# A change to a kernel

A Trainium2 kernel in Tile. Each change is traced through the code before it is run; then its result is given, and at the end why.

## The inputs

From the reference program:

~~~python
kernel_name = 'mk_gnn_resnorm_d4_gnn_r16_b4ee9a'
~~~

The reference program's inputs, by name, type and shape:

~~~text
x: float32 [6250, 128]
src: int32 [200000]
dst: int32 [200000]
edge_attr_3: float32 [200000, 3]
edge_weight1: float32 [200000, 1]
L0_gnn_t_emb: float32 [128]
L0_gnn_g1: float32 [128]
L0_gnn_bn1: float32 [128]
L0_gnn_W1: float32 [128, 128]
L0_gnn_b1: float32 [128]
L0_gnn_Wt1: float32 [128, 128]
L0_gnn_bt1: float32 [128]
L0_gnn_g2: float32 [128]
L0_gnn_bn2: float32 [128]
L0_gnn_W2: float32 [128, 128]
L0_gnn_b2: float32 [128]
L0_gnn_Wt2: float32 [128, 128]
L0_gnn_bt2: float32 [128]
L1_gnn_W: float32 [128, 128]
L1_gnn_att_src: float32 [4, 32]
L1_gnn_att_dst: float32 [4, 32]
L1_gnn_bias: float32 [128]
L2_gnn_Wq: float32 [128, 128]
L2_gnn_bq: float32 [128]
L2_gnn_Wk: float32 [128, 128]
L2_gnn_bk: float32 [128]
L2_gnn_Wv: float32 [128, 128]
L2_gnn_bv: float32 [128]
L2_gnn_We1: float32 [128, 1]
L2_gnn_be1: float32 [128]
L2_gnn_We2: float32 [8, 128]
L2_gnn_be2: float32 [8]
L2_gnn_Wo: float32 [128, 128]
L2_gnn_bo: float32 [128]
L2_gnn_ln_g: float32 [128]
L2_gnn_ln_b: float32 [128]
L3_gnn_W_msg: float32 [256, 128]
L3_gnn_b_msg: float32 [128]
L3_gnn_W_upd: float32 [256, 128]
L3_gnn_b_upd: float32 [128]
~~~

## The kernel

This version passes the check below. Parts that the changes do not touch are left out, as marked.

~~~python
import math
from contextlib import ExitStack
import concourse.bass as bass
import concourse.tile as tile
from concourse import mybir
from concourse._compat import with_exitstack
from concourse.masks import make_identity
F32 = mybir.dt.float32
I32 = mybir.dt.int32
BF16 = mybir.dt.bfloat16
AF = mybir.ActivationFunctionType
ALU = mybir.AluOpType
AX = mybir.AxisListType
DVE = mybir.EngineType.DVE
# ... lines 15 to 17 left out
P = 128
N = 6250
E = 200000
C = 128
NB = 49
NL = N - (NB - 1) * P
NK = NB + 1
T = 1568
TL = E - (P - 1) * T
G = 4
GE = G * P
NG = (P * T + NK * (GE - 1)) // GE
NC = NG * G
U = 9
M = 2048
QB = M // P
NS = (E + P - 1) // P
SLACK = 1536
DUE = [E * math.sqrt(min(1.0, (b + 1) * P / N)) + SLACK for b in range(NB)]
KEYBIT = 0x40000000
LAST = 8191
NONE = NB * P - 1
# ... lines 40 to 45 stand in the diff
        self.ctx, self.tc, self.nc, self.i, self.out = ctx, tc, tc.nc, ins, out
    def pool(self, stack, name, bufs=1, space=None):
        kw = {} if space is None else {"space": space}
        return stack.enter_context(self.tc.tile_pool(name=name, bufs=bufs, **kw))
    def row(self, pool, ap, n, name):
        t = pool.tile([P, n], F32, name=name)
        self.nc.sync.dma_start(t, bass.AP(tensor=ap.tensor, offset=ap.offset, ap=[[0, P], [1, n]]))
# ... lines 53 to 61 left out
    def weight_t(self, pool, ap, name):
        nc, n = self.nc, ap.shape[0]
        t = pool.tile([P, n], F32, name=name)
        with self.tc.tile_pool(name="wt", bufs=1) as sb, self.tc.tile_pool(name="wtp", bufs=1, space=PSUM) as ps:
# ... lines 66 to 71 left out
    def bc(self, ap, shape):
        return ap.to_broadcast(shape)
    def edges(self, cols, g, u):
        return cols[:, bass.ds((g + u) * G, G)]
    def block(self, table, g, u, engines=(DVE,)):
        return self.nc.values_load(
            table[0:1, bass.ds(g + u, 1)],
            engines=list(engines),
            min_val=0,
# ... lines 81 to 86 stand in the diff
        nc.vector.tensor_copy(st, self.edges(idx, g, u))
        rows = pool.tile([P, G, width], F32, name=name)
        for j in range(G):
            nc.gpsimd.indirect_dma_start(
                out=rows[:, j, :],
                out_offset=None,
                in_=table[:, :],
# ... lines 94 to 96 left out
    def onehot(self, pool, loc, g, u, iota):
        oh = pool.tile([P, G, P], F32, name="oh")
        self.nc.vector.tensor_tensor(
            out=oh,
            in0=self.edges(loc, g, u).unsqueeze(2).to_broadcast([P, G, P]),
            in1=iota[:, None, :].to_broadcast([P, G, P]),
# ... lines 103 to 112 left out
    def to_table(self, table, t):
        self.nc.sync.dma_start(table.rearrange("(b p) d -> p b d", p=P), t)
    def layernorm(self, pool, v, out, gain=None, bias=None):
# ... lines 116 to 131 left out
        if gain is not None:
            nc.vector.tensor_mul(out, out, gain[:, None, :].to_broadcast(shape))
            nc.vector.tensor_add(out, out, bias[:, None, :].to_broadcast(shape))
# ... lines 135 to 154 left out
    def constants(self):
# ... lines 156 to 161 left out
        self.ones = c.tile([P, P], F32, name="ones")
        nc.vector.memset(self.ones, 1.0)
        self.before = c.tile([P, P], F32, name="before")
        self.node = self.pcol()
        nc.vector.tensor_scalar(self.before, self.iota, self.node, None, op0=ALU.is_gt)
# ... lines 167 to 228 left out
    def keys(self, sb, first, second):
# ... lines 230 to 232 left out
        with self.tc.tile_pool(name="ks", bufs=1) as tmp:
# ... lines 234 to 242 left out
    def counts(self, pool, junk, k):
# ... lines 244 to 247 left out
        for b in range(NB):
            nc.scalar.activation(t, k, AF.Sign, bias=self.begins[:, b : b + 1], accum_out=c[:, b + 1 : b + 2])
        return c
    def plan(self, pool, c, table, of):
        nc = self.nc
        begin = pool.tile([P, M // GE], I32, name=of + "_begin")
        blk = pool.tile([P, M // GE], F32, name=of + "_blk")
        fill = pool.tile([P, M // GE], I32, name=of + "_fill")
        with ExitStack() as st:
            tmp = self.pool(st, "pn")
# ... lines 258 to 264 stand in the diff
            nc.vector.tensor_single_scalar(n, n, GE.bit_length() - 1, op=ALU.logical_shift_right)
            nf = tmp.tile([NB, 1], F32, name="pn_nf")
            nc.vector.tensor_copy(nf, n)
            w = tmp.tile([NB, 2], F32, name="pn_w")
            nc.vector.memset(w[:, 0:1], 1.0)
            ln = tmp.tile([NB, 1], F32, name="pn_ln")
            nc.vector.tensor_scalar_mul(ln, pl[:, 0:1], 0.5)
            nc.vector.scalar_tensor_tensor(w[:, 1:2], nf, -float(GE), ln, op0=ALU.mult, op1=ALU.add)
            nc.tensor.matmul(pl[:, 1:2], self.before[:NB, :NB], nf, start=True, stop=False)
            nc.tensor.matmul(pl[:, 1:2], self.ident[:NB, :NB], nf, start=False, stop=True)
            e = tmp.tile([NB, 1], F32, name="pn_e")
            nc.vector.tensor_copy(e, pl[:, 1:2])
            m = tmp.tile([NB, 4 * P], F32, name="pn_m")
            nc.vector.tensor_scalar(m, self.groups4[:NB, :], e, None, op0=ALU.is_ge)
# ... lines 279 to 284 stand in the diff
                nc.tensor.matmul(pp[:, :, q], m[:, q :: k], w, start=True, stop=True)
            nc.vector.tensor_add(begin, self.begin4, pp[:, 1, :])
            nc.vector.tensor_copy(blk, pp[:, 0, :])
            nc.vector.tensor_copy(fill, pp[:, 0, :])
            nc.vector.tensor_scalar(
                fill,
                fill,
# ... lines 292 to 297 left out
    def lateness(self, pool, c):
        nc = self.nc
        late = pool.tile([1, 1], I32, name="late")
        with self.tc.tile_pool(name="lt", bufs=1) as tmp, self.tc.tile_pool(name="ltp", bufs=1, space=PSUM) as ps:
            p = ps.tile([NB, 2], F32, name="lt_ps")
            nc.tensor.matmul(p[:, 0:1], c[:, 1:], self.ones[:, 0:1], start=True, stop=True)
# ... lines 304 to 307 left out
            nc.vector.tensor_scalar(due, due, -2.0 * E, float(P * M - 2 * SLACK), op0=ALU.mult, op1=ALU.add)
            l = tmp.tile([NB, 1], F32, name="lt_l")
            nc.vector.tensor_tensor(out=l, in0=p[:, 0:1], in1=due[:NB, :], op=ALU.is_lt)
            nc.tensor.matmul(p[0:1, 1:2], l, self.ones[:NB, 0:1], start=True, stop=True)
            nc.vector.tensor_copy(late, p[0:1, 1:2])
        return late
    def spread(self, begin, flat, to):
        nc = self.nc
        rows = flat.rearrange("(n o) -> n o", o=1)
        for u in range(M // GE):
            nc.gpsimd.indirect_dma_start(
                out=to[:, u * GE : (u + 1) * GE],
# ... lines 320 to 323 left out
    def filled(self, k, blk, fill):
        nc = self.nc
        q = M // GE
        with self.tc.tile_pool(name="fl", bufs=2) as pool:
            for u in range(q):
# ... lines 329 to 333 left out
                nc.vector.copy_predicated(part, off.bitcast(I32), fill[:, u : u + 1].to_broadcast([P, GE]))
    def sort(self, sb, out, cur, load=None):
# ... lines 336 to 338 left out
        with ExitStack() as st:
            given, nxt = cur, sb.tile([P, M], F32, name="k1")
# ... lines 341 to 343 left out
            if load is not None:
# ... lines 345 to 348 left out
            def step(f, g, cols, d, l, mirror=False):
# ... lines 350 to 352 left out
                if load is not None:
# ... lines 354 to 359 left out
            def turned(f, l, hf):
                out = []
                for a, name in ((f, "turn"), (l, "turn_l")):
# ... lines 363 to 369 left out
                    out.append(p)
                return out
            nc.vector.tensor_scalar(nxt, cur, self.sign, None, op0=ALU.mult)
            cur, nxt = nxt, ca
            for k in range(1, 12):
                for q in range(k - 1, -1, -1):
                    step(cur, nxt, slice(0, M), 1 << q, load, q == k - 1)
                    cur, nxt = nxt, cur
            assert nxt is ca
            nxt = given
            if load is not None:
# ... lines 381 to 383 left out
            for k in range(12, 19):
                j = k - 12
                d = 1 << j
                for hf, cols in enumerate(halves):
                    ps = turned(cur, load, hf)
# ... lines 389 to 391 left out
                    if load is not None:
                        nc.scalar.copy(cl[:, cols], ps[1])
                    if k < 18:
                        pv = p.rearrange("p (m e s d) -> p m e s d", e=2, s=2, d=d)
                        ov = o.rearrange("p (m e d) -> p m e d", e=2, d=d)
                        to = ca[:, cols].rearrange("p (m e s d) -> p m e s d", e=2, s=2, d=d)
                        nc.scalar.activation(ov[:, :, 0, :], pv[:, :, 0, 1, :], AF.Copy, scale=-1.0)
                        nc.scalar.activation(ov[:, :, 1, :], pv[:, :, 1, 1, :], AF.Copy, scale=1.0)
                        if load is not None:
# ... lines 401 to 411 left out
                        self.swap(pv[:, :, 0, 0, :], ov[:, :, 0, :], to[:, :, 0, 0, :], to[:, :, 0, 1, :], w)
                        for s, op in ((0, ALU.min), (1, ALU.max)):
                            nc.vector.scalar_tensor_tensor(
                                to[:, :, 1, s, :], pv[:, :, 1, 0, :], -1.0, ov[:, :, 1, :], op0=ALU.mult, op1=op
                            )
                    else:
# ... lines 418 to 420 left out
                        if load is not None:
# ... lines 422 to 424 left out
                l = None if load is None else cl
# ... lines 426 to 429 left out
                for c in range(0, HM, HM // 2):
                    part = [slice(c, c + HM // 2), slice(HM + c, HM + c + HM // 2)]
                    w = None if load is None else (wk, mk, *(l[:, p] for p in part))
# ... lines 433 to 435 left out
                for hf, cols in enumerate(halves):
# ... lines 437 to 445 left out
                    if load is not None:
                        nc.scalar.copy(load[:, cols], ps[1])
                    ends.append((a, ov))
                for hf, cols in enumerate(halves):
                    a, ov = ends[hf]
                    w = None if load is None else (wk, mk, *self.pairs(load[:, cols], 64))
                    self.swap(a, ov, *self.pairs(nxt[:, cols], 64), w)
                    u, v = nxt, cur
                    for q in range(5, -1, -1):
                        step(u, out if k == 18 and q == 0 else v, cols, 1 << q, load)
                        u, v = v, u
                cur, nxt = u, v
    def places(self, k, to):
        with self.tc.tile_pool(name="pl", bufs=1) as pool:
            self.places_in(pool, k, to)
    def places_in(self, pool, k, to):
# ... lines 462 to 469 left out
        nc.scalar.dma_start(to.rearrange("(p k) e -> p (k e)", p=P), b)
    def ordered(self, ic, oc, st, dram, deg):
# ... lines 472 to 477 left out
        with ExitStack() as s2:
# ... lines 479 to 492 left out
            for a, to in ((k, flat2), (l, flat3)):
                nc.scalar.dma_start(to.rearrange("(p t) -> p t", p=P), a)
# ... lines 495 to 504 left out
    def by_chunk(self, ps, k, to):
        nc = self.nc
        v = to.rearrange("p (r q) -> p q r", q=QB)
# ... lines 508 to 525 left out
    def outgoing(self, c, dram, kl, blk, fill):
# ... lines 527 to 533 left out
        with self.tc.tile_pool(name="oge", bufs=1) as sb, self.tc.tile_pool(name="ogp", bufs=2, space=PSUM) as ps:
# ... lines 535 to 542 left out
    def incoming(self, c, dram, kp, blk, fill):
# ... lines 544 to 548 left out
        same = dram.tile([1 << 18], F32, name="in_same")
        place = dram.tile([M * P // GE, GE], BF16, name="in_place")
        ends = dram.tile([2, M * P // GE], F32, name="in_ends")
        with self.tc.tile_pool(name="ex", bufs=1) as sb, self.tc.tile_pool(name="exp", bufs=2, space=PSUM) as ps:
# ... lines 553 to 576 left out
            for q in range(0, QB, 4):
# ... lines 578 to 580 left out
                nc.scalar.activation(fv[:, q : q + 4, :], p, AF.Identity, scale=-1.0, bias=low)
        return loc, idx, first, flags, same, place, ends
    def adjacency(self, hold, flat, counted):
# ... lines 584 to 589 left out
        def scatter(c0, c1):
            for q in range(c0, c1):
# ... lines 592 to 597 left out
                tc.declare_no_dep(d.ins, group="adj", reason="each pair has a place of its own")
                tc.declare_no_dep(d.ins, group="strips", reason="strips of blocks whose pairs are all sent")
                tc.add_to_no_dep_group("adj", d.ins)
        top = ExitStack()
        sc = self.pool(top, "sk")
        kx = sc.tile([P, M + 2], F32, name="kx")
        key = sc.tile([P, P * QB], F32, name="key")
        with ExitStack() as st:
# ... lines 606 to 608 left out
            with ExitStack() as s2:
# ... lines 610 to 627 left out
                run = sb.tile([P, M], F32, name="run")
                cnt = sb.tile([P, M], F32, name="cnt")
                nc.vector.tensor_mul(cnt, ne[:, :M], pos)
                nc.vector.tensor_tensor_scan(run, cnt, cnt, 0.0, op0=ALU.max, op1=ALU.max)
                ps = self.pool(s2, "srp", 1, PSUM)
                pr = ps.tile([1, P], F32, name="pr")
                nc.tensor.transpose(pr, run[:, M - 1 : M], self.ident)
# ... lines 635 to 638 left out
                nc.vector.tensor_tensor_scan(rr[:, 1:], pr, nil, 0.0, op0=ALU.max, op1=ALU.max)
# ... lines 640 to 643 left out
                nc.vector.scalar_tensor_tensor(run, run, carry, pos, op0=ALU.max, op1=ALU.subtract)
                nc.vector.scalar_tensor_tensor(cnt, run, -1.0, ne[:, 1:], op0=ALU.add, op1=ALU.mult)
# ... lines 646 to 648 left out
                for q in range(0, QB, 4):
                    for a, to, eng in ((kx[:, 1:], keyv, "v"), (cnt, numv, "a")):
# ... lines 651 to 653 left out
                        if eng == "v":
                            nc.vector.tensor_copy(to[:, q : q + 4, :], p)
                        else:
                            nc.scalar.activation(to[:, q : q + 4, :], p, AF.Copy, scale=-1.0)
            with ExitStack() as s2:
# ... lines 659 to 663 left out
                for r0, r1 in ((0, 14), (14, 50), (50, P)):
# ... lines 665 to 669 left out
                    t1 = sb.tile([P, n], I32, name="t1")
                    nc.vector.tensor_scalar(
                        t1, k, P - 1, 13, op0=ALU.bitwise_and, op1=ALU.logical_shift_left
# ... lines 673 to 677 left out
                    nc.vector.scalar_tensor_tensor(
                        t1, k, 63 << 20 | 63 << 7, t1, op0=ALU.bitwise_and, op1=ALU.bitwise_or
                    )
                    a = adr[:, c0:c1]
                    nc.vector.tensor_tensor(out=a, in0=t1, in1=t2, op=ALU.bitwise_or)
# ... lines 683 to 690 left out
        top.close()
        return cnts, scatter
    def degrees(self, deg):
        nc, i = self.nc, self.i
        nc.vector.memset(deg, 0.0)
        with ExitStack() as st:
# ... lines 697 to 710 left out
            for q in range(0, T, W):
                m = sb.tile([P, NB, W], BF16, name="dg_m", bufs=2)
                shape = [P, NB, W]
                nc.vector.tensor_tensor(
                    out=m,
                    in0=b[:, None, q : q + W].to_broadcast(shape),
                    in1=it[:, :NB].unsqueeze(2).to_broadcast(shape),
                    op=ALU.is_equal,
                )
                for k in range(0, W, K):
                    oh = mk.tile([P, K, P], BF16, name="dg_oh")
                    shape = [P, K, P]
                    nc.vector.tensor_tensor(
                        out=oh,
                        in0=l[:, q + k : q + k + K].unsqueeze(2).to_broadcast(shape),
                        in1=it[:, None, :].to_broadcast(shape),
# ... lines 727 to 757 left out
    def normalized(self, pool, v, out, gain=None, bias=None):
# ... lines 759 to 768 left out
        if gain is not None:
            nc.vector.tensor_mul(out, out, gain)
            nc.vector.tensor_add(out, out, bias)
    def projection(self, sb, ps, v, weight, take):
        nc = self.nc
        held = {}
# ... lines 775 to 784 left out
    def layer0(self, x, deg, front, rest):
        nc, i = self.nc, self.i
        with ExitStack() as st:
# ... lines 788 to 796 left out
            for n in ("1", "2"):
# ... lines 798 to 801 left out
                with ExitStack() as s2:
                    cs = self.pool(s2, "l0c")
                    wt = self.weight(cs, i["L0_gnn_Wt" + n], "wt")
# ... lines 805 to 808 left out
                    nc.tensor.matmul(pt, t_col.to_broadcast([P, P]), wt, start=True, stop=True)
                    nc.vector.tensor_add(shift, shift, pt)
                par.append((w, gain, bn, shift))
# ... lines 812 to 846 left out
            r = nc.values_load(
                late[0:1, 0:1],
                min_val=0,
                max_val=NB,
                skip_runtime_bounds_check_because="it is a count of blocks",
            )
            with self.tc.If(r < 1) as early:
# ... lines 854 to 859 left out
    def layer1_front(self, pool):
        nc, i = self.nc, self.i
        H, D = 4, 34
# ... lines 863 to 865 left out
        def begin(st):
# ... lines 867 to 880 left out
            def take(b, p):
                t = kept[b % 3]
                nc.scalar.copy(t[:, :, :F], p.rearrange("p (h d) -> p h d", h=H))
                nc.vector.tensor_mul(tmp, both, p[:, None, :].to_broadcast([P, 2, C]))
# ... lines 885 to 899 left out
    def layer1(self, x, deg, edges):
        nc, i = self.nc, self.i
        H, D = 4, 34
        F = D - 2
        BG = 9
        BC, BH = BG * G, BG * H
        table, loc, idx, first, flags, same, place, ends = edges
        with ExitStack() as st:
# ... lines 908 to 914 left out
            with ExitStack() as s2:
# ... lines 916 to 930 left out
                nc.vector.scalar_tensor_tensor(gsel, gsel, 0.0, gs2, op0=ALU.is_ge, op1=ALU.mult)
                hst = cs.tile([H, BH], F32, name="hst")
                with self.tc.tile_pool(name="l1s", bufs=1, space=PSUM) as ps:
                    p = ps.tile([H, BH], F32, name="hst_ps")
                    nc.tensor.transpose(p, hsel, self.ident[:BH, :BH])
                    nc.vector.tensor_copy(hst, p)
                ev = cs.tile([H, 2, NG], F32, name="ev")
                nc.sync.dma_start(
                    ev, bass.AP(tensor=ends.tensor, offset=ends.offset, ap=[[0, H], [M * P // GE, 2], [1, NG]])
                )
                run = cs.tile([H, BG + 1], F32, name="run0")
                nc.vector.memset(run, -BIG)
                gp = self.pool(s2, "l1g", 3)
                wk = self.pool(s2, "l1w", 3)
                bp = self.pool(s2, "l1b", 2)
                ps = self.pool(s2, "l1p", 2, PSUM)
                p1 = self.pool(s2, "l1q", 1, PSUM)
                near = p1.tile([P, 512], F32, name="near")
                iota = near[:, :P]
                nc.vector.tensor_copy(iota, self.iota)
                def fetch(t):
                    got = gp.tile([P, BC, H * D], F32, name="at_rows")
                    pe = ps.tile([P, 2, 512], F32, name="pe", bufs=1)
                    HC = BC // 2
                    for u in range(BG):
                        g = t * BG + u
                        for j in range(G):
                            c = g * G + j
                            nc.gpsimd.indirect_dma_start(
                                out=got[:, u * G + j, :],
                                out_offset=None,
                                in_=rows[:, :],
                                in_offset=bass.IndirectOffsetOnAxis(ap=idx[:, c : c + 1], axis=0),
                            )
                        lr = wk.tile([P, GE], BF16, name="lr")
                        nc.sync.dma_start(lr, place[g : g + 1, :].to_broadcast([P, GE]))
                        oht = wk.tile([P, GE], BF16, name="oht")
                        nc.vector.tensor_scalar(oht, lr, self.node, None, op0=ALU.is_equal)
                        take = wk.tile([P, 3 * 2 * H], BF16, name="take")
                        blk = self.block(table, g, 0)
                        nc.vector.tensor_copy(take, tab_f[:, bass.ds(blk * (3 * 2 * H), 3 * 2 * H)])
                        for j in range(G):
                            nc.tensor.matmul(
                                pe[:, (u * G + j) // HC, (u * G + j) % HC * 24 :][:, :24], oht[:, j * P : (j + 1) * P], take, start=True, stop=True
                            )
                    to = bp.tile([P, BC, 2 * H], F32, name="to")
                    tv = to.rearrange("p (b c) k -> p b c k", b=2)
                    pv = pe[:, :, : HC * 24].rearrange("p b (c k) -> p b c k", k=24)
                    nc.vector.tensor_copy(tv, pv[:, :, :, : 2 * H])
                    nc.vector.tensor_add(tv, tv, pv[:, :, :, 2 * H : 4 * H])
                    nc.vector.tensor_add(tv, tv, pv[:, :, :, 4 * H :])
                    return got, to.rearrange("p (u j) (k h) -> p k j u h", j=G, k=2)
                def greatest(t, got, to):
                    nonlocal run
                    g0 = t * BG
                    fl = bp.tile([BH, GE + 1], F32, name="fl")
                    sm = bp.tile([BH, GE], F32, name="sm")
                    for d, s, n in ((fl, flags, GE + 1), (sm, same, GE)):
                        for u in range(BG):
                            nc.sync.dma_start(
                                d[u * H : (u + 1) * H, :],
                                bass.AP(tensor=s.tensor, offset=s.offset + (g0 + u) * GE, ap=[[0, H], [1, n]]),
                            )
                    c0 = g0 * G
                    score = got.rearrange("p (u j) (h d) -> p j u h d", j=G, d=D)[:, :, :, :, D - 1]
                    fs = first[:, c0 : c0 + BC].rearrange("p (u j) -> p j u", j=G)
                    sc = bp.tile([P, G, BG, H], F32, name="sc")
                    nc.vector.tensor_add(sc, to[:, 1], fs.unsqueeze(3).to_broadcast([P, G, BG, H]))
                    nc.vector.tensor_max(sc, sc, score)
# ... lines 1000 to 1004 left out
                    m1 = bp.tile([BH, GE], F32, name="m1")
                    nc.vector.tensor_tensor_scan(m1, fl[:, :GE], pt, -BIG, op0=ALU.add, op1=ALU.max)
                    dl = bp.tile([BH, BG], F32, name="dl")
# ... lines 1008 to 1010 left out
                    nxt = bp.tile([H, BG + 1], F32, name="run")
                    nc.vector.tensor_copy(nxt[:, 0:1], run[:, BG : BG + 1])
                    nc.vector.tensor_tensor_scan(
                        nxt[:, 1:], ev[:, 0, g0 : g0 + BG], ch[:H, :BG], run[:, BG : BG + 1], op0=ALU.add, op1=ALU.max
                    )
                    run = nxt
                    ci = bp.tile([H, BG], F32, name="ci")
                    nc.vector.tensor_add(ci, nxt[:, :BG], ev[:, 1, g0 : g0 + BG])
                    m2 = bp.tile([BH, GE], F32, name="m2")
# ... lines 1020 to 1024 left out
                    cin = bp.tile([BH, 1], F32, name="cin")
                    nc.vector.tensor_reduce(out=cin, in_=dl, axis=AX.X, op=ALU.add)
                    nc.tensor.transpose(ch[0:1, 4 * BG : 4 * BG + BH], cin, self.ident[:BH, :BH])
                    old = bp.tile([1, BH], F32, name="old")
                    nc.scalar.copy(old, ch[0:1, 4 * BG : 4 * BG + BH])
# ... lines 1030 to 1033 left out
                    return pm.rearrange("p j (u h) -> p j u h", h=H), old
                def weights(t, got, to, top, old):
                    shape = [P, G, BG, H]
                    c0 = t * BC
                    gv = got.rearrange("p (u j) (h d) -> p j u h d", j=G, d=D)
                    z = bp.tile([P, 3, G, BG, H], F32, name="z")
                    nc.vector.tensor_add(z[:, 0], gv[:, :, :, :, D - 1], to[:, 0])
                    nc.vector.tensor_add(z[:, 1], to[:, 1], to[:, 0])
                    nc.vector.tensor_add(z[:, 2], top, to[:, 0])
                    fo = bp.tile([1, BH], F32, name="fo")
                    fv = fo.rearrange("p (u h) -> p u h", h=H)
                    nc.vector.tensor_add(fv, old.rearrange("p (u h) -> p u h", h=H), to[0:1, 0, 0])
                    zf = z.rearrange("p k j u h -> p (k j u h)")
                    nc.vector.scalar_tensor_tensor(zf, zf, 0.2, zf, op0=ALU.mult, op1=ALU.max)
                    nc.vector.scalar_tensor_tensor(fo, fo, 0.2, fo, op0=ALU.mult, op1=ALU.max)
                    nc.vector.tensor_sub(fo, fo, z[0:1, 2, 0].rearrange("p u h -> p (u h)"))
                    nc.vector.tensor_sub(z[:, :2], z[:, :2], z[:, 2:3].to_broadcast([P, 2, G, BG, H]))
                    fs = first[:, c0 : c0 + BC].rearrange("p (u j) -> p j u", j=G)
                    nc.vector.tensor_add(z[:, 1], z[:, 1], fs.unsqueeze(3).to_broadcast(shape))
                    nc.vector.tensor_scalar_min(zf[:, : 2 * BC * H], zf[:, : 2 * BC * H], 0.0)
                    n = BC * H
                    wt = near[:, P + t % 2 * n : P + (t % 2 + 1) * n].rearrange("p (j u h) -> p j u h", j=G, h=H)
                    nc.scalar.activation(wt, z[:, 0], AF.Exp)
                    nc.scalar.activation(gv[:, :, :, :, D - 1], z[:, 1], AF.Exp)
                    nc.scalar.activation(fo, fo, AF.Exp)
                    nc.vector.tensor_scalar_add(fo, fo, -1.0)
                    return wt, fo
                def sums(t, got, wt, fo):
                    for u in range(BG):
                        g = t * BG + u
                        rv = got[:, u * G : (u + 1) * G, :]
                        vv = rv.rearrange("p j (h d) -> p j h d", d=D)[:, :, :, : D - 1]
                        nc.vector.tensor_mul(vv, vv, wt[:, :, u, :].unsqueeze(3).to_broadcast([P, G, H, D - 1]))
                        oh = self.onehot(wk, loc, g, 0, iota)
                        p = ps.tile([P, H * D + H], F32, name="at_ps")
                        for j in range(G):
                            nc.tensor.matmul(p[:, : H * D], oh[:, j, :], rv[:, j, :], start=j == 0, stop=j == G - 1)
                        nc.tensor.matmul(
                            p[:, H * D :], oh[0:1, 0, :], fo[:, u * H : (u + 1) * H], start=True, stop=True
                        )
                        blk = self.block(table, g, 0)
                        a = acc_f[:, bass.ds(blk * (H * D), H * D)]
                        aw = a.rearrange("p (h d) -> p h d", d=D)
                        nc.vector.scalar_tensor_tensor(
# ... lines 1078 to 1092 stand in the diff
                hr = cs.tile([P, NB, H * D], F32, name="hr")
                nc.sync.dma_start(hr, rows.rearrange("(b p) d -> p b d", p=P))
                h = cs.tile([P, NB, C], F32, name="h")
                none = cs.tile([P, NB], F32, name="none")
                nc.vector.tensor_scalar(none, deg[:, :NB], 0.0, None, op0=ALU.is_equal)
                own = cs.tile([P, NB, H], F32, name="own")
                nc.vector.tensor_add(own, av[:, :, :, D - 1], none.unsqueeze(2).to_broadcast([P, NB, H]))
                r = cs.tile([P, NB, H], F32, name="r")
                nc.vector.tensor_add(r, av[:, :, :, F], own)
                nc.vector.tensor_scalar_add(r, r, 1e-16)
                nc.vector.reciprocal(r, r)
                for b in range(NB):
                    hv = h[:, b, :].rearrange("p (h d) -> p h d", h=H)
                    shape = [P, H, F]
                    nc.vector.tensor_mul(
                        hv,
                        hr[:, b, :].rearrange("p (h d) -> p h d", d=D)[:, :, :F],
                        own[:, b, :].unsqueeze(2).to_broadcast(shape),
                    )
                    nc.vector.tensor_add(hv, hv, av[:, b, :, :F])
                    nc.vector.tensor_mul(hv, hv, r[:, b, :].unsqueeze(2).to_broadcast(shape))
                nc.vector.tensor_add(h, h, bias[:, None, :].to_broadcast([P, NB, C]))
# ... lines 1115 to 1117 left out
    def layer2(self, x, edges):
        nc, i = self.nc, self.i
        H, D = 8, C // 8
        W = H * (D + 1)
        R = C + W
        BG = 7
        BC = BG * G
        table, loc, idx, length, lengths, places = edges
        with ExitStack() as st:
# ... lines 1127 to 1129 left out
            NT = NG // BG
# ... lines 1131 to 1139 left out
            for k in range(4):
                nc.sync.dma_start(
                    b2[32 * k : 32 * k + H, :], bass.AP(tensor=be2.tensor, offset=be2.offset, ap=[[1, H], [1, 1]])
                )
            cut = self.cutoff(length)
            pcol = sb.tile([P, 1], F32, name="pcol2")
            nc.vector.tensor_copy(pcol, self.node)
# ... lines 1147 to 1152 stand in the diff
                nc.scalar.dma_start(begin[:, 0:1], table[0:1, :NG:BG])
                nc.scalar.dma_start(begin[: NT - 1, 1:2], table[0:1, BG:NG:BG])
            held = st.enter_context(ExitStack())
            q = self.pool(held, "l2q").tile([P, NK, C], F32, name="q")
            nc.vector.memset(q[:, NB, :], 0.0)
            with ExitStack() as s3:
                cs = self.pool(s3, "l2c")
# ... lines 1160 to 1182 left out
            slots = [gp.tile([P, G, R], F32, name=f"kvr{k}") for k in range(11)]
            own = len(slots)
            slots += [
# ... lines 1186 to 1190 left out
            bp = self.pool(held, "l2b", 2)
# ... lines 1192 to 1196 left out
            exps = near[:, P : P + BC * H].rearrange("p (c h) -> p c h", h=H)
            halves = [(u, min(4, BG - u)) for u in range(0, BG, 4)]
            def load(g0):
                lr, le = [], []
                for u, n in halves:
                    lr.append(bp.tile([P, 4, GE], BF16, name="lr"))
                    nc.sync.dma_start(
                        lr[-1][:, :n, :], places[g0 + u : g0 + u + n, :].unsqueeze(0).to_broadcast([P, n, GE])
                    )
                    le.append(bp.tile([P, 4, GE], F32, name="le"))
                    nc.sync.dma_start(
                        le[-1][:, :n, :], lengths[g0 + u : g0 + u + n, :].unsqueeze(0).to_broadcast([P, n, GE])
# ... lines 1209 to 1216 stand in the diff
                        out=kvr[:, j, :],
                        out_offset=None,
                        in_=rows[:, :],
                        in_offset=bass.IndirectOffsetOnAxis(ap=idx[:, c : c + 1], axis=0),
                    )
                return kvr
            def score(g, u, s, kvr, lr):
                oht = wk.tile([P, GE], F32, name="oht")
                nc.vector.tensor_scalar(oht, lr[u // 4][:, u % 4, :], pcol, None, op0=ALU.is_equal)
                blk = self.block(table, g, 0, (ACT,))
                qb = wk.tile([P, C], F32, name="qb")
                nc.scalar.copy(qb, q_f[:, bass.ds(blk * C, C)])
                pq = ps.tile([P, G, C], F32, name="pq")
                for j in range(G):
                    nc.tensor.matmul(pq[:, j, :], oht[:, j * P : (j + 1) * P], qb, start=True, stop=True)
                keys = kvr[:, :, :C]
                nc.vector.tensor_mul(keys, keys, pq)
                nc.vector.tensor_reduce(
                    out=s[:, u * G : (u + 1) * G, :],
                    in_=keys.rearrange("p j (h d) -> p j h d", d=D),
                    axis=AX.X,
                    op=ALU.add,
                )
            def hidden(le):
                for (u, n), a in zip(halves, le):
                    nc.scalar.activation(a[:, :n, :], a[:, :n, :], AF.Silu, scale=w1, bias=b1)
            def bias(q, le):
                n = halves[q][1]
                m = 32 * n
                pb = pb1.tile([P, GE], F32, name="pb")
                for k in range(n):
                    nc.tensor.matmul(
                        pb[32 * k : 32 * k + 32, :], w2, le[q][:, k, :], start=True, stop=True, tile_position=(0, 32 * k)
                    )
                bt = wk.tile([P, GE], F32, name="bt", bufs=2)
                nc.scalar.activation(bt[:m, :], pb[:m, :], AF.Identity, bias=b2[:m, :])
                return bt
            def complete(g0, s, bts):
                for (u0, n), bt in zip(halves, bts):
                    m = 32 * n
                    pt = pb1.tile([P, G, P], F32, name="pt")
                    for j in range(G):
                        nc.tensor.transpose(pt[:, j, :m], bt[:m, j * P : (j + 1) * P], self.ident[:m, :m])
                    sv = s[:, u0 * G : (u0 + n) * G, :].rearrange("p (u j) h -> p u j h", j=G)
                    pv = pt.rearrange("p j (u k) -> p u j k", k=32)[:, :n, :, :H]
                    nc.vector.tensor_add(sv, sv, pv)
                cc = slice(g0 * G, g0 * G + BC)
                nc.vector.tensor_mul(s, s, cut[:, cc].unsqueeze(2).to_broadcast([P, BC, H]))
                pad = wk.tile([P, BC], F32, name="pad")
                nc.vector.tensor_scalar(pad, loc[:, cc], 0.0, -BIG, op0=ALU.is_lt, op1=ALU.mult)
                nc.vector.tensor_add(s, s, pad.unsqueeze(2).to_broadcast([P, BC, H]))
            def weights(t, s):
                m = bp.tile([P, H], F32, name="m")
                nc.vector.tensor_reduce(out=m, in_=s.rearrange("p c h -> p h c"), axis=AX.X, op=ALU.max)
                pm = pb1.tile([P, P + H], F32, name="pm")
                nc.tensor.transpose(pm[:H, :P], m, self.ident)
                top = tops[:, t : t + 1]
                nc.vector.tensor_reduce(out=top, in_=pm[:H, :P], axis=AX.X, op=ALU.max)
                if t:
                    nc.vector.tensor_max(top, top, tops[:, t - 1 : t])
                nc.tensor.matmul(pm[:, P:], top.to_broadcast([H, P]), self.ident[:H, :H], start=True, stop=True)
                mb = bp.tile([P, H], F32, name="mb", bufs=3)
                nc.vector.tensor_copy(mb, pm[:, P:])
                nc.vector.tensor_sub(s, s, mb[:, None, :].to_broadcast([P, BC, H]))
                nc.scalar.activation(exps, s, AF.Exp)
                return mb
            def sums(g, u, mb, old, kvr):
                blk = self.block(table, g, 0)
                a = acc_f[:, bass.ds(blk * W, W)]
                if u == 0 and old is not None:
                    f = wk.tile([P, H], F32, name="f")
                    nc.vector.tensor_sub(f, old, mb)
                    nc.scalar.activation(f, f, AF.Exp)
                    av = a.rearrange("p (h d) -> p h d", d=D + 1)
                    nc.vector.tensor_mul(av, av, f.unsqueeze(2).to_broadcast([P, H, D + 1]))
                oh = self.onehot(wk, loc, g, 0, iota)
                v = kvr[:, :, C:]
                vv = v.rearrange("p j (h d) -> p j h d", d=D + 1)
                w = exps[:, u * G : (u + 1) * G, :]
                nc.vector.tensor_mul(vv, vv, w.unsqueeze(3).to_broadcast([P, G, H, D + 1]))
                p = ps.tile([P, W], F32, name="v_ps")
# ... lines 1298 to 1330 stand in the diff
            nc.vector.tensor_copy(bf, begin)
            nc.vector.memset(bf[0:1, 0:1], 0.0)
            last = wk.tile([NT, NB], F32, name="last")
            nc.vector.tensor_scalar(last, self.iota[:NT, :NB], bf[:, 0:1], None, op0=ALU.is_ge)
            nc.vector.scalar_tensor_tensor(
                last, self.iota[:NT, :NB], bf[:, 1:2], last, op0=ALU.is_lt, op1=ALU.mult
            )
            pm = pb1.tile([P, P + H], F32, name="pm")
            nc.tensor.transpose(pm[:NT, :H], tops, self.ident[:H, :H])
            tt = wk.tile([NT, H], F32, name="tt")
            nc.vector.tensor_copy(tt, pm[:NT, :H])
            each = wk.tile([NT, NB, H], F32, name="each")
            nc.vector.tensor_mul(
                each,
                last.unsqueeze(2).to_broadcast([NT, NB, H]),
                tt[:, None, :].to_broadcast([NT, NB, H]),
            )
            pr = pb1.tile([P, GE], F32, name="pb")
            nc.tensor.matmul(
# ... lines 1350 to 1356 stand in the diff
            self.layer2_end(x, acc, ref, H, D)
    def cutoff(self, length):
        nc = self.nc
        with self.tc.tile_pool(name="cut", bufs=1) as sb:
            half_pi = sb.tile([P, 1], F32, name="half_pi")
            nc.vector.memset(half_pi, math.pi / 2)
            t = sb.tile([P, NC], F32, name="cut_t")
# ... lines 1364 to 1370 left out
            nc.scalar.activation(t, t, AF.Sin, scale=-2 * math.pi, bias=half_pi)
# ... lines 1372 to 1375 left out
    def layer2_end(self, x, acc, scale, H, D):
        nc, i = self.nc, self.i
        shape = [P, NB, C]
        with ExitStack() as s2:
# ... lines 1380 to 1391 left out
            for b in range(NB):
                nc.vector.tensor_mul(
                    o[:, b, :].rearrange("p (h d) -> p h d", d=D),
                    av[:, b, :, :D],
                    r[:, b, :].unsqueeze(2).to_broadcast([P, H, D]),
# ... lines 1397 to 1401 left out
            nc.vector.tensor_add(h, h, bo[:, None, :].to_broadcast(shape))
# ... lines 1403 to 1406 left out
    def layer3(self, x, deg):
        nc, i = self.nc, self.i
        with ExitStack() as st:
# ... lines 1410 to 1416 left out
            with ExitStack() as s2:
# ... lines 1418 to 1422 left out
                for k, (a, to) in enumerate(((wm1, lower), (wm2, both[:, C:]), (bc.to_broadcast([P, P]), bm))):
                    p = ps.tile([P, C], F32, name=f"l3w{k}")
                    nc.tensor.matmul(p, a, wu2, start=True, stop=True)
                    nc.vector.tensor_copy(to, p)
# ... lines 1427 to 1444 left out
    def run(self, layers=4):
# ... lines 1446 to 1469 left out
def tile_gnn(ctx, tc, ins, out):
    k = Gnn(ctx, tc, ins, out)
    k.constants()
    k.run()
# ... lines 1474 to 1493 left out
~~~

## The check

Each version is built for the chip and then run in the instruction-level simulator with its race detector on. The run must end, and the outputs must be finite and agree with the reference within bounds. A version can fail by a data race, a semaphore race, a deadlock, NaN or inf, wrong values, a read of memory that it has not written, or a refusal by the build. The simulator fills memory that was never written with NaN and refuses most reads of bytes that still belong to an earlier tile. Tile gives a tile its slot at its first write; tiles of one tag take their slots in the order in which the code first writes them, while other ready work may be reordered; a deadlock over slots is found when the kernel is built.

## Change 1, to the kernel above

~~~diff
--- before.py
+++ after.py
@@ -40,6 +40,8 @@
 PADKEY = NB * P + P - 1
 PADLOC = -73.0
 BIG = 1e30
+USED = 4 * P - 1
+MEAN = E // GE + NB // 2
 assert NL + 16 <= P and NG % U == 0 and NC <= P * QB and T <= M
 class Gnn:
     def __init__(self, ctx, tc, ins, out):
@@ -81,6 +83,14 @@
             max_val=NK - 1,
             skip_runtime_bounds_check_because="it is clamped where it is made",
         )
+    def more(self, table, n):
+        used = self.nc.values_load(
+            table[0:1, USED : USED + 1],
+            min_val=0,
+            max_val=NG,
+            skip_runtime_bounds_check_because="a block wastes less than a group",
+        )
+        return self.tc.If(used > n)
     def gather(self, pool, table, idx, g, u, width, name):
         nc = self.nc
         st = pool.tile([P, G], I32, name=name + "_idx")
@@ -258,7 +268,7 @@
             ps = self.pool(st, "pnp", 1, PSUM)
             both = tmp.tile([P, NB], F32, name="pn_both")
             nc.vector.tensor_sub(both, c[:, :NB], c[:, 1:])
-            pl = ps.tile([NB, 2], F32, name="pn_len")
+            pl = ps.tile([NB, 3], F32, name="pn_len")
             nc.tensor.matmul(pl[:, 0:1], both, self.ones[:, 0:1], start=True, stop=True)
             n = tmp.tile([NB, 1], I32, name="pn_n")
             nc.vector.tensor_scalar(n, pl[:, 0:1], 0.5, float(GE - 1), op0=ALU.mult, op1=ALU.add)
@@ -279,6 +289,8 @@
             pb = ps.tile([1, 4 * P], F32, name="pn_pb")
             nc.tensor.matmul(pb, w[:, 0:1], m, start=True, stop=True)
             nc.vector.tensor_copy(table, pb)
+            nc.tensor.matmul(pl[0:1, 2:3], nf, self.ones[:NB, 0:1], start=True, stop=True)
+            nc.vector.tensor_copy(table[:, USED : USED + 1], pl[0:1, 2:3])
             k = M // GE
             pp = ps.tile([P, 2, k], F32, name="pn_pp")
             for q in range(k):
@@ -1078,15 +1090,20 @@
                             aw, p[:, H * D :].unsqueeze(2).to_broadcast([P, H, D]), 1.0, aw, op0=ALU.add, op1=ALU.mult
                         )
                         nc.vector.tensor_add(a, a, p[:, : H * D])
+                def batches(t0, t1):
+                    cur = fetch(t0)
+                    for t in range(t0, t1):
+                        got, to = cur
+                        top, old = greatest(t, got, to)
+                        wt, fo = weights(t, got, to, top, old)
+                        if t + 1 < t1:
+                            cur = fetch(t + 1)
+                        sums(t, got, wt, fo)
                 NT = NG // BG
-                cur = fetch(0)
-                for t in range(NT):
-                    got, to = cur
-                    top, old = greatest(t, got, to)
-                    wt, fo = weights(t, got, to, top, old)
-                    if t + 1 < NT:
-                        cur = fetch(t + 1)
-                    sums(t, got, wt, fo)
+                most = -(-(MEAN + 6) // BG)
+                batches(0, most)
+                with self.more(table, most * BG):
+                    batches(most, NT)
             with ExitStack() as s2:
                 cs = self.pool(s2, "l1e")
                 bias = self.row(cs, i["L1_gnn_bias"], C, "bias")
@@ -1147,6 +1164,8 @@
             acc = sb.tile([P, NK, W], F32, name="acc")
             nc.gpsimd.memset(acc, 0.0)
             tops = sb.tile([H, NT], F32, name="tops")
+            nc.vector.memset(tops, 0.0)
+            final = sb.tile([P, H], F32, name="final")
             begin = sb.tile([NT, 2], I32, name="begin")
             nc.vector.memset(begin, NK)
             with nc.allow_non_contiguous_dma(reason="a hundred words, once"):
@@ -1209,8 +1228,7 @@
                     )
                 return lr, le
             def rows_of(g):
-                left = NG - 1 - g
-                kvr = slots[g % len(slots)] if left >= TAIL else slots[(TAIL - 1 - left + FIRST) % own]
+                kvr = slots[g % len(slots)] if g < LEFT else slots[(g - LEFT + FIRST) % own]
                 for j in range(G):
                     c = g * G + j
                     nc.gpsimd.indirect_dma_start(
@@ -1298,33 +1316,39 @@
                 for j in range(G):
                     nc.tensor.matmul(p, oh[:, j, :], v[:, j, :], start=j == 0, stop=j == G - 1)
                 nc.vector.tensor_add(a, a, p)
-            TAIL = 11
-            n = NG - TAIL
-            FIRST = next(k % len(slots) for k in range(n - len(slots), n) if k % len(slots) < own)
-            lr, le = load(0)
-            old = s = mb = got = None
-            for t in range(NT + 1):
-                g0 = t * BG
-                if t:
-                    mb = weights(t - 1, s)
-                if t < NT:
-                    s1 = bp.tile([P, BC, H], F32, name="s")
-                    got1, bts = [], []
-                    hidden(le)
-                for u in range(BG):
-                    if t < NT:
-                        got1.append(rows_of(g0 + u))
-                        score(g0 + u, u, s1, got1[u], lr)
-                        if u in (3, BG - 1):
-                            bts.append(bias(u // 4, le))
-                    if t:
-                        sums(g0 - BG + u, u, mb, old, got[u])
-                if t < NT:
-                    complete(g0, s1, bts)
-                    s, got = s1, got1
-                    if t + 1 < NT:
-                        lr, le = load(g0 + BG)
-                old = mb
+            most = -(-(MEAN + 4) // BG)
+            LEFT = most * BG - own
+            FIRST = next(k % len(slots) for k in range(LEFT - len(slots), LEFT) if k % len(slots) < own)
+            def batches(t0, t1, old):
+                lr, le = load(t0 * BG)
+                s = mb = got = None
+                for t in range(t0, t1 + 1):
+                    g0 = t * BG
+                    if t > t0:
+                        mb = weights(t - 1, s)
+                    if t < t1:
+                        s1 = bp.tile([P, BC, H], F32, name="s")
+                        got1, bts = [], []
+                        hidden(le)
+                    for u in range(BG):
+                        if t < t1:
+                            got1.append(rows_of(g0 + u))
+                            score(g0 + u, u, s1, got1[u], lr)
+                            if u in (3, BG - 1):
+                                bts.append(bias(u // 4, le))
+                        if t > t0:
+                            sums(g0 - BG + u, u, mb, old, got[u])
+                    if t < t1:
+                        complete(g0, s1, bts)
+                        s, got = s1, got1
+                        if t + 1 < t1:
+                            lr, le = load(g0 + BG)
+                    if t > t0:
+                        old = mb
+                nc.vector.tensor_copy(final, mb)
+            batches(0, most, None)
+            with self.more(table, most * BG):
+                batches(most, NT, final)
             nc.sync.dma_start(x_f, kept)
             ref = sb.tile([P, NB, H], F32, name="ref")
             bf = wk.tile([NT, 2], F32, name="bf")
@@ -1350,7 +1374,7 @@
                 pr[:, : NB * H], self.ones[:NT, :], each.rearrange("t b h -> t (b h)"), start=True, stop=True
             )
             nc.vector.tensor_sub(
-                ref, pr[:, : NB * H].rearrange("p (b h) -> p b h", h=H), old[:, None, :].to_broadcast([P, NB, H])
+                ref, pr[:, : NB * H].rearrange("p (b h) -> p b h", h=H), final[:, None, :].to_broadcast([P, NB, H])
             )
             nc.scalar.activation(ref, ref, AF.Exp)
             held.close()
~~~

### Trace

1. The diff, hunk by hunk.
 - Constants `USED = 4 * P - 1` = 511 and `MEAN = E // GE + NB // 2`.
 - New `more`: loads `table[0:1, 511:512]` into registers and opens `tc.If(used > n)`.
 - `plan`: PSUM tile `pn_len` goes from 2 to 3 columns.
 - `plan`: a 1x1 matmul into `pl[0:1, 2:3]`, then a copy into word 511 of `table`.
 - `layer1`: the loop becomes `batches(0, most)` plus a conditional `batches(most, NT)`.
 - `layer2`: `tops` gets a memset, and a new tile `final` [P, 8] F32 is made in `sb`.
 - `layer2`: `rows_of` picks slots by `LEFT` in place of `TAIL`.
 - `layer2`: the loop becomes `batches(t0, t1, old)`, run once plainly and once under the If; `ref` subtracts `final`.

2. Numbers. E // GE = 390 and NB // 2 = 24, so MEAN = 414. NG = (128*1568 + 50*511)//512 = 226254//512 = 441. Layer 1: BG = 9, NT = 49, most = ceil(420/9) = 47, limit 423. Layer 2: BG = 7, NT = 63, most = ceil(418/7) = 60, limit 420. Both limits lie below NG, so neither second range is empty.

3. Is word 511 free? `block` reads `g + u`, at most 440. `begin` reads `table[0:1, :NG:BG]`, at most 434. `pb` is `[1, 4 * P]`, so the table has 512 words and 511 is in bounds. In the printed part of `plan`, `blk` and `fill` come from `pp`, not from `table`. The write follows `nc.vector.tensor_copy(table, pb)` on the same engine, and Tile orders that overlap. The omitted users of the table are not visible; every printed one stays below 441.

4. Is the new matmul legal and correct? The stationary operand is `nf` [49, 1] and the moving one is `self.ones[:NB, 0:1]`; both are F32 starting at partition 0, with a 1x1 output at partition 0. `lateness` has the same shape in `p[0:1, 1:2]`. The value is the sum of ceil(len/512) over blocks, an exact integer in fp32. `start=True` clears the written bits of bank x quadrant 0, but not data, by the Trainium skill's PSUM page. The accumulating pair on `pl[:, 1:2]` ended with `stop=True` and was copied to `e` before this matmul, so no open group loses bits. `pl[:, 0:1]` was read into `n` and `ln` earlier. The tile needs 12 bytes per partition, inside one bank. The copy is PSUM F32 to SBUF by VectorE, into the integer table that `values_load` and the I32 `begin` already use. Three adjacent columns in one bank read by VectorE and written by TensorE are serialised by Tile.

5. Can `used` leave [0, 441]? Its maximum is (200000 + 49*511)/512 = 439.5, so 439. It stays in range.

6. Does skipping groups lose edges? Blocks are packed from group 0, so groups 0 to used-1 hold all real blocks and later groups carry block NB = 49. If `used > 423` is false, groups 423 to 440 touch only `acc` block 49. The printed layer 1 output reads blocks below NB in `for b in range(NB)`. At used = 423 the last real group is 422, which the first range covers. At 424 the If is taken. The boundary is right. Layer 2 works the same with 419 and 420.

7. Layer 1 state across the split. `run` is `nonlocal` in `greatest`, so trip 47 inside the If reads trip 46's tile through `run[:, BG : BG + 1]`. The tag `run` has two buffers: trip 45's tile was last read in trip 46, so its slot is free for trip 47. Trip 46 fetches nothing because `t + 1 < t1` is false, and the If body begins with `fetch(47)`, whose `at_rows` and `to` have their own first writes. `pe` has `bufs=1` and is drained by each fetch's copies. No tile made inside the If is read after it: after the loop the code reads `rows` and `av`. `run` is not read again. No cyclic wait for slots follows.

8. Is `blk` stale inside the If? `blk = self.block(table, g, 0)` is issued in the body for each group, so its registers are loaded on the taken path. `used` itself is loaded without an engine list, as `late` is before `tc.If(r < 1)`, so each engine has the condition.

9. Layer 2 slots. own = 11 and LEFT = 420 - 11 = 409. The count of extra slots is left out; call the length L. Let r = 409 % L. If r < 11, FIRST = r: group 409 takes the slot last used by 409 - L, and on wrapping, group 420 - r takes slot 0, last used by 409 - r, 11 groups before. If r >= 11, FIRST = 0, and group 409 takes a slot last used by 409 - r, at least 11 before. `sums(g)` is written just after `rows_of(g+7)`, so a distance of 11 never overwrites rows in use. For g = 420 to 440, `(g - 409 + FIRST) % own` keeps that distance. The If body touches only own slots, so restoring `x_f` afterwards has no extra conflict there.

10. Layer 2 loop by hand. t = 0: `s1`, gathers and scores; `old` stays None because `if t > t0` guards it. t = 1: `mb = weights(0, s)`, sums with old None, then old = mb. t = 60: `mb = weights(59, s)`, sums of groups 413 to 419, then `tensor_copy(final, mb)`. `mb` has three buffers and two are live. This matches the removed loop, which also left old None after t = 0.

11. Taken branch: `load(420)`, t = 60 scores only; t = 61 calls `weights(60, s)`, which takes the max with `tops[:, 59:60]`, already written. `sums(..., old=final)` rescales by exp(final - mb), the correct step from batch 59. Later old = mb. The end overwrites `final` after that read, which Tile orders. At t = 63 `weights(62, s)` is last.

12. Untaken branch: who writes `tops[:, 60:63]`? `nc.vector.memset(tops, 0.0)` does. `begin` rows 60 to 62 hold 49 in column 0, so `iota < 49` is never `>= 49` and `last` is 0 there. Row 59 column 1 is table[420] = 49 when used <= 420, so the blocks that end in batch 59 choose `tops[:, 59]`. The subtraction uses `final`, batch 59's running max. Each exponent matches the scale in `acc`. No NaN enters, since 0 * 0 = 0.

13. Tags after the If: `pm`, `pb`, `last`, `tt` and `each` come after all in-body readers in code order. Names dropped by the diff (`n`, `TAIL`, `old`) have no reader in the printed rest; the closures bind their own `n`. SBUF grows by 32 bytes for `final`; the total cannot be formed from what is printed.

14. Weighing. No fault was found. The riskiest new access is the unconditional read of `tops` and `final` after a branch that may be skipped; the memset and the copy ending `batches(0, most, None)` close it. What remains is Tile's handling of rotating tags across a large If, and an unseen space margin. The forecast is a pass.

Verdict before the run: it passes the check (chance of passing: 82 in 100).

### Result

The version deadlocked.

~~~text
DeadlockException: Deadlock detected!
Tile run_46335 (needed by I-46336, InstTensorCopy from kernel.py::1024) is waiting for a slot of tag 'run' (without tag= or offset=, a tile's tag is its name) of pool 'l1b' (bufs=2); all of that tag's slots are held by run_45473, run_45908.
If the tiles on a line above must be live at the same time, raise bufs= for their tag or give some of them another tag.
  line 1514, in kernel: with tile.TileContext(nc) as tc:
~~~

## Trying a fix

The message has a third `run` tile waiting at `nc.vector.tensor_copy(nxt[:, 0:1], run[:, BG : BG + 1])` while both `l1b` slots are held. The waiting tile is most likely trip 48's, the holders those of trips 46 and 47. Trip 46's tile is made before the If, but trip 47 reads it inside. An If is scheduled as one discrete unit, so that tile is likely released only after it; trips 47 and 48 need two more slots. The change's `with self.more(table, most * BG):` set this off. A repair must carry the maximum into the If without a rotating slot. The fixed `run0` tile can hold it, without the space that a third buffer takes. Layer 2 already carries `final` in `sb`, so it needs no such mend.

~~~diff
--- before.py
+++ after.py
@@ -1102,5 +1102,8 @@
                 NT = NG // BG
                 most = -(-(MEAN + 6) // BG)
+                start = run
                 batches(0, most)
+                nc.vector.tensor_copy(start, run)
+                run = start
                 with self.more(table, most * BG):
                     batches(most, NT)
~~~

Trip 46's `run` tile now has its last reader, the copy into `run0`, before the If, so its slot comes free. Trip 47 reads `run0`, and trips 47 and 48 take the two `l1b` slots. All ten columns are written before the copy, and no space is added. The remaining risk is a fault in layer 2's If or in left-out lines that the deadlock hid; the printed carried tiles there do not rotate, so a pass is likely. Chance of passing: 83 in 100.

The patched version passed the check.

The pass confirms that the patch cures the fault for the check; the patched version was not run on a chip. It does not confirm which trips the held tiles belong to. The patch gives up no part of the change and adds one small copy. "A repair must carry the maximum into the If without a rotating slot" is too strong: by the count of slots, `bufs=3` for the tag would also do; neither that nor the space it takes was tested.

## Why change 1 failed

The rule is Tile's: instructions inside an If form one unit that does not interleave with those outside, and a tile's release waits for all its accessors. A tile made before the If and read in it thus keeps its slot through the whole body. This reading of the deadlock agrees with the pass.

Before the change there was no If in this loop. Each trip's tile came free after the next trip had read it, so two slots served any number of trips.

On a chip. The build stops while the instructions are being ordered, so no program exists and nothing reaches a chip.

On a chip. The build stops while the instructions are being ordered, so no program exists and nothing reaches a chip.

The trace in hindsight. Step 7 went wrong. It noted that trip 47 reads trip 46's tile, found a slot for trip 47 and concluded "No cyclic wait for slots follows". It stopped one trip early: NT - most = 49 - 47 = 2, so the body makes a second `nxt`, and the slot of trip 46's tile had to be counted as held to the end of the If.

Step 7 also checked that no tile made inside is read after the If, which is the opposite direction from the fault. Step 14 left "Tile's handling of rotating tags across a large If" as a remainder without counting it. In the patched version trip 47 reads the fixed tile `run0`, as layer 2 reads `final`.

To carry over. When a change puts code under an If, such as the tail of a loop, list each tile made before it and read inside, treat its slot as held until the If ends, and count the tag's remaining slots over every trip in the body, not only the first. A carried value in a rotating tag can be copied to a tile of its own before the If.
